# A change to a kernel

A Trainium2 kernel in raw Bass. Each change is traced through the code before it is run; then its result is given, and at the end why.

## The inputs

From the reference program:

~~~python
kernel_name = 'mk_flamingo_gated_d1_seqx_r8_5dbd93'
~~~

The reference program's inputs, by name, type and shape:

~~~text
x: float32 [8, 128, 256]
ctx_2048: float32 [8, 128, 256]
g_xattn: float32 [1]
g_ffn: float32 [1]
L0_xattn_ssm_kernel: float32 [16, 256]
L0_xattn_D: float32 [16]
L0_ffn_w_norm: float32 [256]
L0_ffn_w_router: float32 [256, 32]
L0_ffn_w_gate: float32 [32, 256, 176]
L0_ffn_w_up: float32 [32, 256, 176]
L0_ffn_w_down: float32 [32, 176, 256]
L0_ffn_sw_gate: float32 [256, 704]
L0_ffn_sw_up: float32 [256, 704]
L0_ffn_sw_down: float32 [704, 256]
L0_ffn_w_shared_gate: float32 [256, 1]
~~~

## The kernel

This version passes the check below. Parts that the changes do not touch are left out, as marked.

~~~python
import concourse.bass as bass
from concourse import mybir
from contextlib import ExitStack
F32, F32R, BF16, I32, U32 = mybir.dt.float32, mybir.dt.float32r, mybir.dt.bfloat16, mybir.dt.int32, mybir.dt.uint32
ALU, ACT, AX = mybir.AluOpType, mybir.ActivationFunctionType, mybir.AxisListType
def build(nc, x, ctx, g_xattn, g_ffn, ker, skip, w_norm, w_router, w_gate, w_up, w_down, sw_gate, sw_up,
          sw_down, w_sgate, out, filt_dram, slots_dram, yexp_dram):
    B, P, L = x.shape
    NHEAD = ker.shape[0]
    HD = P // NHEAD
    E, D, F = w_gate.shape
    FS = sw_gate.shape[1]
    TOPK, CAP = 4, 128
    EPS_LN, EPS_RMS = 1e-5, 1e-6
    GB = 2
    G = B // GB
    NB = L // P
    GC = NHEAD * GB * HD
    QH = 4
    UNITS = NB * NHEAD // QH
    HALF = F // 2
    NS = FS // F
    NR = E + 1
    RW, RX = 4, 2
    UN = 2 * RW
    FIRST = 6
    FILL = 2
    ZROWS = E * CAP // P
    SKIP_ROW = 8192.0
    with ExitStack() as es:
        sb = lambda name, shape, dt=F32: es.enter_context(nc.sbuf_tensor(name, shape, dt))
        sem = lambda name: es.enter_context(nc.semaphore(name))
        bank = [es.enter_context(nc.psum_tensor(f"bank{i}", [P, 512], F32)) for i in range(8)]
        ident = sb("ident", [P, P])
        before = sb("before", [P, P], BF16)
# ... lines 36 to 40 left out
        tanh_g = sb("tanh_g", [P, 2])
# ... lines 42 to 68 left out
        arg = sb("arg", [P, B, NR + TOPK])
        onehot = sb("onehot", [P, GB, TOPK, E])
        chosen = sb("chosen", [P, B, E], BF16)
        pick = sb("pick", [P, GB, TOPK, E])
        rowf, dropf = (sb(n, [P, GB, TOPK]) for n in ("rowf", "dropf"))
        pos, posc, kept, wtmp = (sb(n, [P, B, TOPK]) for n in ("pos", "posc", "kept", "wtmp"))
        sumr, rsum, den, rden = (sb(n, [P, B]) for n in ("sumr", "rsum", "den", "rden"))
        row_put = sb("row_put", [P, B * TOPK], I32)
        row_get = sb("row_get", [P, B * TOPK], I32)
        w_tok = sb("w_tok", [P, B, TOPK])
        w_sh = sb("w_sh", [P, B])
# ... lines 80 to 84 left out
        wdn = sb("wdn", [HALF, 2 * RW, 2, D])
        act_g = sb("act_g", [P, 2, F])
        act_u = sb("act_u", [P, 2, F])
        ex = arg
        with ExitStack() as first_use:
            early = lambda name, shape: first_use.enter_context(nc.sbuf_tensor(name, shape, F32))
# ... lines 91 to 101 left out
        ye = toep_flat[:, 2 * RX * D:4 * RX * D].rearrange("p (n d) -> p n d", d=D)
        aT = toep_flat[0:HALF, 4 * RX * D + 4 * P:4 * RX * D + 8 * P].rearrange("p (u c t) -> p u c t", u=2, c=2)
        back = kv[:].rearrange("p g m h n -> p (g m h n)")[:, 0:B * TOPK * D].rearrange("p (t k d) -> p t k d", t=B, k=TOPK)
        def sems(names):
            return [sem(n) for n in names.split()]
        in_filt, in_gates, in_small, in_shared, filt_out, slots_zeroed, rows_put, out_done = sems(
# ... lines 108 to 117 left out
        dve_step, ve_ready, sd_ready, rq_ready, rev_ready, q_ready, t_in, t_out = sems(
            "dve_step ve_ready sd_ready rq_ready rev_ready q_ready t_in t_out")
        kv_ready, kv0_ready, unit_done, unit_read, oT_ready, oT_out = sems("kv_ready kv0_ready unit_done unit_read oT_ready oT_out")
        rv_ask, rv_got, norm_ready, gain_ready, z_ready, base_ready, xnT_out, xnT_ready, logits_done, arg_ready, ex_ready = sems(
            "rv_ask rv_got norm_ready gain_ready z_ready base_ready xnT_out xnT_ready logits_done arg_ready ex_ready")
        chosen_ready, rank_done, route_ready = sems("chosen_ready rank_done route_ready")
        xt_done, x_hi, x_lo, w_hi, w_lo, gu_done, silu_done, a_ready, at_done, at_ready, dn_done, y_ready = sems(
            "xt_done x_hi x_lo w_hi w_lo gu_done silu_done a_ready at_done at_ready dn_done y_ready")
        xs_hi_ready, xs_ready, sgu_done, ssilu_done, sa_ready, sat_done, sat_hi, sat_ready, sdn_done, sy_read = sems(
            "xs_hi_ready xs_ready sgu_done ssilu_done sa_ready sat_done sat_hi sat_ready sdn_done sy_read")
        added, tile_ready = sems("added tile_ready")
        B_OUT = bank[2]
        B_XT = bank[7]
        B_LOG = B_RANK = bank[3]
        UB = [bank[6], bank[0], bank[1], bank[4], bank[5]]
        MORE = UNITS * G // 2
        unit_bank = lambda v: UB[1 + v % 4] if v < MORE else UB[(v - MORE) % 5]
        last_user = lambda v: v - 4 if v < MORE else v - 5
        prep_bank = lambda g, n: bank[2 + 4 * (g % 2) + n]
        def after(eng, semaphore, count, least):
            if not isinstance(count, int) or count >= least:
                eng.wait_ge(semaphore, count)
        block = es.enter_context(nc.Block())
        def w_load(eng, pair, slot):
            two = lambda w: w.rearrange("(n e) r f -> n e r f", e=2)[bass.ds(pair, 1)].rearrange(
                "n e (p c) f -> p (n e) (c f)", c=2)
            eng.dma_start(wgu[:, 2 * slot:2 * slot + 2, 0].rearrange("p e c f -> p e (c f)"), two(w_gate)).then_inc(in_w[slot], 16)
            eng.dma_start(wgu[:, 2 * slot:2 * slot + 2, 1].rearrange("p e c f -> p e (c f)"), two(w_up)).then_inc(in_w[slot], 16)
            eng.dma_start(wdn[:, 2 * slot:2 * slot + 2].rearrange("p e c f -> p e (c f)"), two(w_down)).then_inc(in_w[slot], 16)
# ... lines 147 to 149 left out
        def _(sp):
# ... lines 151 to 181 left out
            def load_rows(pair, slot):
                sp.dma_start(xe[:, 2 * slot:2 * slot + 2], pair_rows(slots_dram, pair)).then_inc(in_xe[slot], 16)
# ... lines 184 to 196 left out
            NP = E // 2
# ... lines 198 to 203 left out
            def store_tile(t):
                sp.dma_start(out[bass.ds(t, 1)].rearrange("o p n -> p (o n)"),
                             x_sb[:, bass.ds(t, 1)].rearrange("p o n -> p (o n)")).then_inc(out_done, 16)
# ... lines 207 to 212 left out
        def products(eng, g, hh, done):
            for m in range(NB):
                half = cT[:, g % 2, m, hh * GC // 2:(hh + 1) * GC // 2].rearrange("p (n i) -> p n i", i=HD)
                n = GC // 2 // HD
                eng.tensor_tensor(
                    kv[:, g % 2, m, hh * NHEAD // 2:(hh + 1) * NHEAD // 2].rearrange("p h (b j i) -> p (h b) j i", b=GB, j=HD),
                    half.unsqueeze(3).broadcast_to((P, n, HD, HD)),
                    half.unsqueeze(2).broadcast_to((P, n, HD, HD)), ALU.mult).then_inc(done, 1)
        @block.gpsimd
        def _(pool):
            nc.gpsimd.memset(ident[:], 0.0).then_inc(pool_step, 1)
            nc.gpsimd.memset(before[:], 0.0).then_inc(pool_step, 1)
            nc.gpsimd.memset(zeros[:], 0.0).then_inc(pool_step, 1)
            nc.gpsimd.memset(ones[:], 1.0).then_inc(consts, 1)
            pool.wait_ge(pool_step, 3)
            nc.gpsimd.affine_select(out=ident[:], in_=ident[:], compare_op=ALU.not_equal, fill=1.0, base=0,
                                    pattern=[[-1, P]], channel_multiplier=1).then_inc(consts, 1)
            nc.gpsimd.affine_select(out=before[:], in_=before[:], compare_op=ALU.is_ge, fill=1.0, base=0,
                                    pattern=[[-1, P]], channel_multiplier=1).then_inc(consts, 1)
            nc.gpsimd.iota(expert_no[:], [[1, E]], base=0, channel_multiplier=0,
                           allow_small_or_imprecise_dtypes=True).then_inc(consts, 1)
            def group_products(g, halves):
                pool.wait_ge(t_out, 4 * g + 2)
                if g >= 2:
                    pool.wait_ge(unit_done, UNITS * (g - 1))
                for hh in halves:
                    products(nc.gpsimd, g, hh, kv_ready)
            def scatter(p):
                pool.wait_ge(route_ready, p + 1)
                for b in range(GB * p, GB * (p + 1)):
                    for k in range(TOPK):
                        c = b * TOPK + k
                        nc.gpsimd.indirect_dma_start(
                            slots_dram, bass.IndirectOffsetOnAxis(ap=row_put[:, c:c + 1], axis=0), z[:, b, :], None,
                            bounds_check=E * CAP - 1, oob_is_err=False).then_inc(rows_put, 16)
            group_products(0, (1,))
            group_products(1, (0, 1))
            group_products(2, (0, 1))
            pool.wait_ge(split_hi, 1)
            nc.gpsimd.tensor_tensor(sgu[1][:].rearrange("p n c f -> p (n c f)"), sgu_raw.rearrange("p n c f -> p (n c f)"),
                                    sgu[0][:].rearrange("p n c f -> p (n c f)").bitcast(F32), ALU.subtract).then_inc(split_lo, 1)
            group_products(3, (0, 1))
            pool.wait_ge(split_hi, 2)
            nc.gpsimd.tensor_tensor(sdn[1][:].rearrange("p s c d -> p (s c d)"), sdn_raw.rearrange("p s c d -> p (s c d)"),
                                    sdn[0][:].rearrange("p s c d -> p (s c d)").bitcast(F32), ALU.subtract).then_inc(split_lo, 1)
            pool.wait_ge(slots_zeroed, 16)
            for p in range(G):
                scatter(p)
            with pool.Fori(0, E // UN) as i:
                for u in range(UN):
                    pool.wait_ge(w_hi, i * UN + (u + 1))
                    nc.gpsimd.tensor_tensor(gu_parts[1][:, u % 2].rearrange("p n c f -> p (n c f)"),
                                            wgu[:, u].rearrange("p n c f -> p (n c f)"),
                                            gu_parts[0][:, u % 2].rearrange("p n c f -> p (n c f)").bitcast(F32), ALU.subtract).then_inc(w_lo, 1)
            for n in range(RX):
                pool.wait_ge(y_out[n], 16 * (E // 2 // RX))
            for t in range(B):
                if t >= 2:
                    pool.wait_ge(in_back[t % 2], 16 * TOPK * (t // 2))
                for k in range(TOPK):
                    c = t * TOPK + k
                    nc.gpsimd.indirect_dma_start(back[:, t, k], None, yexp_dram, bass.IndirectOffsetOnAxis(
                        ap=row_get[:, c:c + 1], axis=0)).then_inc(in_back[t % 2], 16)
        @block.scalar
        def _(act):
            A = nc.scalar.activation
            act.dma_start(skip_sb[:], skip.rearrange("(h o) -> h o", o=1)).then_inc(in_filt, 16)
            def reverse(g):
                act.wait_ge(in_ctx[g], 16)
                if g >= 2:
                    act.wait_ge(t_in, 2 * (g - 2) + 1)
                A(ctx_rev[:, g % 2].rearrange("p b m t -> p (b m) t"),
                  ctx_sb[:, GB * g:GB * (g + 1)].rearrange("p b (m t) -> p (b m) t", m=NB)[:, :, ::-1], ACT.Copy).then_inc(rev_ready, 1)
            def root(n, gs):
                act.wait_ge(ve_ready, n)
                A(sd[:, gs], ve[:, gs], ACT.Sqrt).then_inc(sd_ready, 1)
            def normalise(g):
                act.wait_ge(rq_ready, 2 if g else 1)
                if g >= 2:
                    act.wait_ge(t_in, 2 * (g - 1))
                for j in range(GB):
                    b = GB * g + j
                    A(q_sb[:, g % 2, j], x_sb[:, b], ACT.Identity, bias=nbq[:, b:b + 1], scale=rq[:, b:b + 1]).then_inc(q_ready, 1)
# ... lines 296 to 333 left out
            def roots(p):
                act.wait_ge(rv_ask, 2 * (p + 1))
                A(rv_sd[:], rv_in[:], ACT.Sqrt).then_inc(rv_got, 1)
            def rows(p):
                act.wait_ge(norm_ready, p + 1)
                for j in range(GB):
                    A(z[:, GB * p + j], B_OUT[:, j * L:(j + 1) * L], ACT.Identity, bias=z_bias[:, j:j + 1],
                      scale=rv[:, 1, j:j + 1]).then_inc(z_ready, 1)
            def base(p):
                act.wait_ge(gain_ready, 2 * (p + 1))
                for j in range(GB):
                    A(x_sb[:, GB * p + j], B_OUT[:, j * L:(j + 1) * L], ACT.Identity, bias=b_bias[:, j:j + 1],
                      scale=b_scale[:, j:j + 1]).then_inc(base_ready, 1)
            def rows_T_out(p):
                act.wait_ge(xnT_out, p + 1)
                for c in range(2):
                    A(xnT[:, GB * p:GB * (p + 1), c], B_XT[:].rearrange("p (b c t) -> p b c t", b=GB, c=2)[:, :, c], ACT.Copy,
                      scale=wnc[:, c:c + 1]).then_inc(xnT_ready, 1)
            def exps():
                act.wait_ge(arg_ready, 3)
                A(ex[:], arg[:], ACT.Exp).then_inc(ex_ready, 1)
            def stage(t, u):
                after(act, sgu_done, NS * (t - 1), NS)
                A(xs[0][:, u].rearrange("p c t -> p (c t)"), xnT[:, bass.ds(t, 1)].rearrange("p o c t -> p (o c t)"),
                  ACT.Copy).then_inc(xs_hi_ready, 1)
            def sh_silu(v, u):
                act.wait_ge(sgu_done, v + 1)
                after(act, sa_ready, v - 1, 1)
                A(act_g[:, u], bank[u][:, 0:F], ACT.Silu).then_inc(ssilu_done, 1)
            def sh_aT(v, u):
                act.wait_ge(sat_done, v + 1)
                after(act, sdn_done, v - 1, 1)
                A(aS[0][:, u].rearrange("p c t -> p (c t)"), bank[4 + u][0:HALF, 0:2 * P], ACT.Copy).then_inc(sat_hi, 1)
            def ex_w(e, pair, n):
                slot = n // 2
                if n % 2 == 0:
                    act.wait_ge(in_w[slot], (pair - slot) * (48 // RW) + 48)
                after(act, gu_done, e - 1, 1)
                A(gu_parts[0][:, n % 2].rearrange("p n c f -> p (n c f)"), wgu[:, n].rearrange("p n c f -> p (n c f)"),
                  ACT.Copy).then_inc(w_hi, 1)
# ... lines 374 to 392 left out
            sh_silu(3, 1)
            base(G - 1)
            sh_aT(2, 0)
            for v in range(NS, FILL * NS):
                sh_silu(v, v % 2)
                sh_aT(v - 1, 1 - v % 2)
                if v == NS + 1:
                    stage(FILL, FILL % 2)
                if v in (NS, NS + 2):
                    ex_w((v - NS) // 2, 0, (v - NS) // 2)
            stage(FILL + 1, (FILL + 1) % 2)
            exps()
            sh_aT(FILL * NS - 1, 1)
            def ex_xT(e, u):
                act.wait_ge(xt_done, e + 1)
                after(act, gu_done, e - 1, 1)
                for c in range(2):
                    A(xT_parts[0][:, u, c], bank[2 + u][:, c * P:(c + 1) * P], ACT.Copy, scale=wnc[:, c:c + 1]).then_inc(x_hi, 1)
            def ex_silu(e, u):
                act.wait_ge(gu_done, e + 1)
                if isinstance(e, int) and e < 2:
                    act.wait_ge(sa_ready, FILL * NS)
                else:
                    act.wait_ge(a_ready, e - 1)
                A(act_g[:, u], bank[u][:, 0:F], ACT.Silu).then_inc(silu_done, 1)
            def ex_y(e, pair, n):
                act.wait_ge(dn_done, e + 1)
                slot = n // 2
                after(act, y_out[slot], (pair - slot) * (16 // RX), 1)
                A(ye[:, n], bank[6 + n % 2][:, 0:D], ACT.Copy).then_inc(y_ready, 1)
            def ex_step(t, pair, c, xt=True, gu=True, w=True, y=True):
                if xt:
                    ex_xT(t + 1, (c + 1) % 2)
                if gu:
                    ex_silu(t, c % 2)
                if w:
                    ex_w(t + 2, pair + 1, (c + 2) % UN)
                if y:
                    ex_y(t - 2, pair - 1, (c - 2) % (2 * RX))
# ... lines 432 to 437 left out
            for t in range(E - UN + FIRST, E + 2):
                ex_step(t, t // 2, t % UN, xt=t + 1 < E, gu=t < E, w=False)
                if t == E:
                    act.wait_ge(a_ready, E)
                    sh_silu(FILL * NS, 0)
            for s in range(1, NS):
                v = FILL * NS + s
                sh_silu(v, s % 2)
                sh_aT(v - 1, (s - 1) % 2)
            def sh_tile(t, par, more):
                for s in range(NS):
                    sh_silu(t * NS + s, s % 2)
                    sh_aT(t * NS + (s - 1), (s + 1) % 2)
                    if s == 0 and more:
                        stage(t + 1, 1 - par)
# ... lines 453 to 458 left out
        def _(dve):
            V = nc.vector
            steps = [0]
            def step(ins):
                steps[0] += 1
                ins.then_inc(dve_step, 1)
            def settle():
                dve.wait_ge(dve_step, steps[0])
# ... lines 467 to 470 left out
            def q_stats(g):
                dve.wait_ge(in_x[g], 16)
                for b in range(GB * g, GB * (g + 1)):
                    step(V.bn_stats(stats[:, b], x_sb[:, b]))
            def q_ask(first, last):
                gs = slice(GB * first, GB * (last + 1))
                settle()
                for b in range(gs.start, gs.stop):
                    step(V.bn_aggr(mv[:, b], stats[:, b]))
                settle()
                V.tensor_scalar(ve[:, gs], mv[:, gs, 1], EPS_LN, None, ALU.add).then_inc(ve_ready, 1)
            def q_scales(n, first, last):
                gs = slice(GB * first, GB * (last + 1))
                dve.wait_ge(sd_ready, n)
                step(V.reciprocal(rq[:, gs], sd[:, gs]))
                settle()
                V.scalar_tensor_tensor(out=nbq[:, gs], in0=mv[:, gs, 0], scalar=-1.0, in1=rq[:, gs], op0=ALU.mult,
                                       op1=ALU.mult).then_inc(rq_ready, 1)
# ... lines 489 to 501 left out
            def unit_sum(g, n):
                hq, lb = n // NB, n % NB
                v = UNITS * g + n
                dve.wait_ge(unit_read, v + 1)
                V.tensor_reduce(oT[:, g % 2, lb].rearrange("p (b n) -> p b n", b=GB)[:, :, hq * QH * HD:(hq + 1) * QH * HD],
                                prod[:, v % 3].rearrange("p (b n i) -> p b n i", b=GB, i=HD), AX.X, ALU.add).then_inc(oT_ready, 1)
# ... lines 508 to 548 left out
            def place(p):
                dve.wait_ge(rank_done, p + 1)
                ps = slice(GB * p, GB * (p + 1))
                rank = B_RANK[:, 0:GB * 64].rearrange("p (b n) -> p b n", b=GB)
                step(V.tensor_tensor(pick[:], onehot[:], rank[:, :, 0:E].unsqueeze(2).broadcast_to((P, GB, TOPK, E)), ALU.mult))
                settle()
                step(V.tensor_reduce(pos[:, ps], pick[:], AX.X, ALU.add))
                settle()
                step(V.scalar_tensor_tensor(out=rowf[:], in0=topi[:, ps, 0:TOPK], scalar=float(CAP), in1=pos[:, ps],
                                            op0=ALU.mult, op1=ALU.add))
                step(V.tensor_scalar(dropf[:], pos[:, ps], float(CAP), SKIP_ROW, ALU.is_ge, ALU.mult))
                settle()
                V.tensor_tensor(row_put[:, GB * TOPK * p:GB * TOPK * (p + 1)].rearrange("p (b k) -> p b k", b=GB), rowf[:],
                                dropf[:], ALU.add).then_inc(route_ready, 1)
            def arguments():
                V.tensor_tensor(arg[:, :, 0:E], arg[:, :, 0:E], top[:, :, 0:1].broadcast_to((P, B, E)), ALU.subtract).then_inc(arg_ready, 1)
                V.tensor_scalar(arg[:, :, E:NR], arg[:, :, E:NR], -1.0, None, ALU.mult).then_inc(arg_ready, 1)
                V.tensor_tensor(arg[:, :, NR:], top[:, :, 0:TOPK], top[:, :, 0:1].broadcast_to((P, B, TOPK)),
                                ALU.subtract).then_inc(arg_ready, 1)
            def gather_rows():
                step(V.tensor_scalar(posc[:], pos[:], float(CAP - 1), None, ALU.min))
                step(V.tensor_scalar(kept[:], pos[:], float(CAP), None, ALU.is_lt))
                settle()
                step(V.scalar_tensor_tensor(out=row_get[:].rearrange("p (b k) -> p b k", b=B), in0=topi[:, :, 0:TOPK],
                                            scalar=float(CAP), in1=posc[:], op0=ALU.mult, op1=ALU.add))
            def weights():
                dve.wait_ge(ex_ready, 1)
                step(V.tensor_reduce(sumr[:], ex[:, :, 0:E], AX.X, ALU.add))
                step(V.tensor_scalar(den[:], ex[:, :, E], 1.0, None, ALU.add))
                settle()
                step(V.scalar_tensor_tensor(out=wtmp[:], in0=ex[:, :, NR:], scalar=tanh_g[:, 1:2], in1=kept[:], op0=ALU.mult, op1=ALU.mult))
                step(V.reciprocal(rsum[:], sumr[:]))
                step(V.reciprocal(rden[:], den[:]))
                settle()
                step(V.tensor_scalar(w_sh[:], rden[:], tanh_g[:, 1:2], None, ALU.mult))
                step(V.tensor_tensor(w_tok[:], wtmp[:], rsum[:].unsqueeze(2).broadcast_to((P, B, TOPK)), ALU.mult))
                settle()
            def stage_lo(t, u):
                dve.wait_ge(xs_hi_ready, t + 1)
                V.tensor_tensor(xs[1][:, u].rearrange("p c t -> p (c t)"), xnT[:, bass.ds(t, 1)].rearrange("p o c t -> p (o c t)"),
                                xs[0][:, u].rearrange("p c t -> p (c t)").bitcast(F32), ALU.subtract).then_inc(xs_ready, 1)
            def sh_mul(v, u):
                dve.wait_ge(ssilu_done, v + 1)
                after(dve, sat_done, v - 1, 1)
                V.tensor_tensor(act_u[:, u], act_g[:, u], bank[u][:, F:2 * F], ALU.mult).then_inc(sa_ready, 1)
            def sh_aT(v, u):
                dve.wait_ge(sat_hi, v + 1)
                V.tensor_tensor(aS[1][:, u].rearrange("p c t -> p (c t)"), bank[4 + u][0:HALF, 0:2 * P],
                                aS[0][:, u].rearrange("p c t -> p (c t)").bitcast(F32), ALU.subtract).then_inc(sat_ready, 1)
            def sh_y(t, u):
                dve.wait_ge(sdn_done, t * NS + NS)
                row = x_sb[:, bass.ds(t, 1)].rearrange("p o n -> p (o n)")
                V.scalar_tensor_tensor(out=row, in0=bank[6 + u][:, 0:D], scalar=w_sh[:, bass.ds(t, 1)], in1=row,
                                       op0=ALU.mult, op1=ALU.add).then_inc(sy_read, 1)
            def ex_xT(e, u):
                dve.wait_ge(x_hi, e * 2 + 2)
                for c in range(2):
                    V.scalar_tensor_tensor(out=xT_parts[1][:, u, c], in0=bank[2 + u][:, c * P:(c + 1) * P], scalar=wnc[:, c:c + 1],
                                           in1=xT_parts[0][:, u, c].bitcast(F32), op0=ALU.mult, op1=ALU.subtract).then_inc(x_lo, 1)
# ... lines 608 to 648 left out
            place(G - 1)
            sh_mul(3, 1)
            sh_aT(2, 0)
            for v in range(NS, FILL * NS):
                sh_mul(v, v % 2)
                sh_aT(v - 1, 1 - v % 2)
                if v == NS:
                    arguments()
                if v == NS + 2:
                    gather_rows()
                if v == 2:
                    arguments()
                if v == NS + 1:
                    stage_lo(FILL, FILL % 2)
            stage_lo(FILL + 1, (FILL + 1) % 2)
            sh_aT(FILL * NS - 1, 1)
            ex_xT(0, 0)
            ex_xT(1, 1)
            def ex_mul(e, u):
                dve.wait_ge(silu_done, e + 1)
                after(dve, at_done, e - 1, 1)
                V.tensor_tensor(act_u[:, u], act_g[:, u], bank[u][:, F:2 * F], ALU.mult).then_inc(a_ready, 1)
            def ex_aT(e, u):
                dve.wait_ge(at_done, e + 1)
                after(dve, dn_done, e - 1, 1)
                V.tensor_copy(aT[:, u].rearrange("p c t -> p (c t)"), bank[4 + u][0:HALF, 0:2 * P]).then_inc(at_ready, 1)
            ex_mul(0, 0)
            weights()
            for t in range(1, 4):
                ex_xT(t + 1, (t + 1) % 2)
                ex_mul(t, t % 2)
                ex_aT(t - 1, (t - 1) % 2)
                if t == 1:
                    dve.wait_ge(base_ready, GB * G)
                    for s in range(FILL):
                        sh_y(s, s % 2)
            with dve.Fori(0, (E - 6) // 2) as i:
                for u in range(2):
# ... lines 687 to 691 left out
                ex_mul(t, t % 2)
                ex_aT(t - 1, (t - 1) % 2)
            ex_aT(E - 1, 1)
            def add_row(t, u, k, count=None):
                if k == 0:
                    dve.wait_ge(in_back[u], (t - u) * (16 * TOPK // 2) + 16 * TOPK)
                    if not isinstance(t, int) or t < B - 1:
                        dve.wait_ge(sy_read, t + 1)
                else:
                    dve.wait_ge(added, t * (TOPK - 1) + k if count is None else count)
                row = x_sb[:, bass.ds(t, 1)].rearrange("p o n -> p (o n)")
                last = k == TOPK - 1 and not (isinstance(t, int) and t == B - 1)
                V.scalar_tensor_tensor(out=row, in0=back[:, bass.ds(t, 1), k].rearrange("p o n -> p (o n)"),
                                       scalar=w_tok[:, bass.ds(t, 1), k:k + 1].rearrange("p o k -> p (o k)"),
                                       in1=row, op0=ALU.mult, op1=ALU.add).then_inc(tile_ready if last else added, 1)
            def sh_tile(t, par, more, adds):
                for s in range(NS):
                    sh_mul(t * NS + s, s % 2)
                    sh_aT(t * NS + (s - 1), (s + 1) % 2)
                    if s == 0 and more:
                        stage_lo(t + 1, 1 - par)
                    if s == 1:
                        sh_y(t - 1, 1 - par)
                    adds(s)
            LOOPED = B - FILL - 2
            count_added = [LOOPED * (TOPK - 1)]
            row_done = {}
            def add_late(t, k):
                add_row(t, t % 2, k, row_done.get(t))
                if k < TOPK - 1 or t == B - 1:
                    count_added[0] += 1
                row_done[t] = count_added[0]
            LATE = [[(LOOPED, 0), (LOOPED + 1, 0)]] + [
                [(LOOPED, k), (LOOPED + 1, k), (LOOPED + 2, k - 1)] for k in range(1, TOPK)]
            sh_mul(FILL * NS, 0)
            for s in range(1, NS):
                v = FILL * NS + s
                sh_mul(v, s % 2)
                sh_aT(v - 1, (s - 1) % 2)
            with dve.Fori(0, LOOPED // 2) as i:
                for u in range(2):
                    sh_tile(i * 2 + (FILL + 1 + u), (FILL + 1 + u) % 2, True,
                            lambda s: [add_row(i * 2 + u, u, k) for k in ((), (0,), (1,), (2, 3))[s]])
            sh_tile(B - 1, (B - 1) % 2, False, lambda s: [add_late(t, k) for t, k in LATE[s]])
            for t, k in ((B - 2, 3), (B - 1, 0), (B - 1, 1)):
                add_late(t, k)
            sh_aT(B * NS - 1, 1)
            for t, k in ((B - 1, 2), (B - 1, 3)):
                add_late(t, k)
            dve.wait_ge(added, row_done[B - 1])
            sh_y(B - 1, (B - 1) % 2)
        @block.tensor
        def _(pe):
            T = nc.tensor
            pe.wait_ge(consts, 4)
            def prepare_T(g, n):
                pe.wait_ge(q_ready, GB * (g + 1)) if n else pe.wait_ge(rev_ready, g + 1)
                if g >= 2:
                    pe.wait_ge(t_out, 4 * (g - 2) + 2 * (n + 1))
                for m in range(NB):
                    for j in range(GB):
                        src = q_sb[:, g % 2, j, m * P:(m + 1) * P] if n else ctx_rev[:, g % 2, j, m]
                        last = T.transpose(prep_bank(g, n)[:, (m * GB + j) * P:(m * GB + j + 1) * P], src, ident[:])
                last.then_inc(t_in, 1)
# ... lines 756 to 773 left out
            def out_x(p):
                if p == 0:
                    pe.wait_ge(t_out, 4 * G)
                else:
                    pe.wait_ge(base_ready, GB * p)
                T.matmul(B_OUT[:], ident[:], x_sb[:, GB * p:GB * (p + 1)].rearrange("p b l -> p (b l)"), start=True, stop=False)
# ... lines 780 to 789 left out
            def rows_T(p):
                pe.wait_ge(z_ready, GB * (p + 1))
                for j in range(GB):
                    for c in range(2):
                        last = T.transpose(B_XT[:, (j * 2 + c) * P:(j * 2 + c + 1) * P],
                                           z[:, GB * p + j].rearrange("p (d c) -> p c d", c=2)[:, c], ident[:])
                last.then_inc(xnT_out, 1)
            def logits(p):
                pe.wait_ge(xnT_ready, 2 * (p + 1))
                pe.wait_ge(wr_ready, 1)
                if p:
                    pe.wait_ge(route_ready, p)
                for j in range(GB):
                    for c in range(2):
                        last = T.matmul(B_LOG[:, j * 64:j * 64 + NR], xnT[:, GB * p + j, c], wr[:, c], start=(c == 0), stop=(c == 1))
                last.then_inc(logits_done, 1)
            def ranks(p):
                pe.wait_ge(chosen_ready, p + 1)
                for j in range(GB):
                    b = GB * p + j
                    o = B_RANK[:, j * 64:j * 64 + E]
                    for s in range(b):
                        T.matmul(o, ones[:], chosen[:, s], start=(s == 0), stop=False)
                    last = T.matmul(o, before[:], chosen[:, b], start=(b == 0), stop=True)
                last.then_inc(rank_done, 1)
            PARTS = ((0, 0), (0, 1), (1, 0))
            def sh_gu(v, u, par, s):
                after(pe, sa_ready, v - 1, 1)
                for c in range(2):
                    for n, (a, w) in enumerate(PARTS):
                        last = T.matmul(bank[u][:, 0:2 * F].rearrange("p (n f) -> p n f", n=2), xs[a][:, par, c],
                                        sgu[w][:, :, c, s * F:(s + 1) * F], start=(c == 0 and n == 0), stop=(c == 1 and n == 2))
                last.then_inc(sgu_done, 1)
            def sh_at(v, u):
                pe.wait_ge(sa_ready, v + 1)
                after(pe, sat_ready, v - 1, 1)
                for c in range(2):
                    last = T.transpose(bank[4 + u][0:HALF, c * P:(c + 1) * P],
                                       act_u[:, u].rearrange("p (f c) -> p c f", c=2)[:, c], ident[:])
                last.then_inc(sat_done, 1)
            def sh_dn(t, v, u, par, s):
                pe.wait_ge(sat_ready, v + 1)
                if s == 0:
                    after(pe, sy_read, t - 1, 1)
                for c in range(2):
                    for n, (a, w) in enumerate(PARTS):
                        last = T.matmul(bank[6 + par][:, 0:D], aS[a][:, u, c], sdn[w][:, s, c], start=(s == 0 and c == 0 and n == 0),
                                        stop=(s == NS - 1 and c == 1 and n == 2))
                last.then_inc(sdn_done, 1)
            def sh_unit(t, par, s, first, between=()):
                v = t * NS + s
                if s == 0:
                    pe.wait_ge(xs_ready, t + 1)
                sh_gu(v, s % 2, par, s)
                for step in between:
                    step(G - 1)
                if s >= 1 or not first:
                    sh_at(v - 1, (s - 1) % 2)
                if s >= 2:
                    sh_dn(t, v - 2, s % 2, par, s - 2)
                elif not first:
                    sh_dn(t - 1, v - 2, s % 2, 1 - par, s + 2)
            def sh_end(t, par):
                v = (t + 1) * NS
                sh_dn(t, v - 2, 0, par, NS - 2)
                sh_at(v - 1, 1)
                sh_dn(t, v - 1, 1, par, NS - 1)
            prepare_T(0, 0)
            prepare_T(0, 1)
            prepare_T(1, 0)
# ... lines 860 to 879 left out
            LAST = UNITS * G
# ... lines 881 to 898 left out
            sh_dn(0, 1, 1, 0, 1)
            ranks(G - 1)
            sh_at(2, 0)
            for v in range(NS, FILL * NS):
                sh_unit(v // NS, v // NS % 2, v % NS, False)
            sh_end(FILL - 1, (FILL - 1) % 2)
            def ex_xt(e, pair, n):
                slot = n // 2
                if n % 2 == 0:
                    pe.wait_ge(in_xe[slot], (pair - slot) * (16 // RX) + 16)
                after(pe, x_lo, e * 2 - 2, 1)
                for c in range(2):
                    last = T.transpose(bank[2 + n % 2][:, c * P:(c + 1) * P], xe[:, n].rearrange("p (d c) -> p c d", c=2)[:, c], ident[:])
                last.then_inc(xt_done, 1)
            def ex_gu(e, n):
                u = n % 2
                pe.wait_ge(x_lo, e * 2 + 2)
                pe.wait_ge(w_lo, e + 1)
                if isinstance(e, int) and e < 2:
                    pe.wait_ge(sa_ready, FILL * NS)
                else:
                    pe.wait_ge(a_ready, e - 1)
                for c in range(2):
# ... lines 922 to 925 left out
            def ex_at(e, n):
                u = n % 2
                pe.wait_ge(a_ready, e + 1)
                if isinstance(e, int) and e < 2:
                    pe.wait_ge(sat_ready, FILL * NS)
                else:
                    pe.wait_ge(at_ready, e - 1)
                for c in range(2):
                    last = T.transpose(bank[4 + u][0:HALF, c * P:(c + 1) * P],
                                       act_u[:, u].rearrange("p (f c) -> p c f", c=2)[:, c], ident[:])
                last.then_inc(at_done, 1)
            def ex_dn(e, n):
                u = n % 2
                pe.wait_ge(at_ready, e + 1)
                if isinstance(e, int) and e < 2:
                    pe.wait_ge(sy_read, FILL)
                else:
                    pe.wait_ge(y_ready, e - 1)
                for c in range(2):
                    last = T.matmul(bank[6 + u][:, 0:D], aT[:, u, c], wdn[:, n, c], start=(c == 0), stop=(c == 1))
                last.then_inc(dn_done, 1)
            def ex_step(t, pair, c):
                if not isinstance(t, int) or t + 1 < E:
                    ex_xt(t + 1, pair + (c % 2), (c + 1) % (2 * RX))
                if not isinstance(t, int) or t < E:
                    ex_gu(t, c)
                if not isinstance(t, int) or t >= 2:
                    ex_dn(t - 2, (c - 2) % UN)
                if not isinstance(t, int) or 1 <= t <= E:
                    ex_at(t - 1, (c - 1) % UN)
# ... lines 956 to 961 left out
            for t in range(E - UN + FIRST, E + 1):
                ex_step(t, t // 2, t % UN)
            pe.wait_ge(a_ready, E)
            sh_unit(FILL, FILL % 2, 0, True)
            ex_step(E + 1, (E + 1) // 2, (E + 1) % UN)
            sh_unit(FILL, FILL % 2, 1, True)
            pe.wait_ge(y_ready, E)
            sh_unit(FILL, FILL % 2, 2, True)
            sh_unit(FILL, FILL % 2, 3, True)
            with pe.Fori(0, (B - FILL - 2) // 2) as i:
                for u in range(2):
                    for s in range(NS):
                        sh_unit(i * 2 + (FILL + 1 + u), (FILL + 1 + u) % 2, s, False)
            for s in range(NS):
                sh_unit(B - 1, (B - 1) % 2, s, False)
            sh_end(B - 1, (B - 1) % 2)
_INS = ["x", "ctx_2048", "g_xattn", "g_ffn", "L0_xattn_ssm_kernel", "L0_xattn_D", "L0_ffn_w_norm", "L0_ffn_w_router",
        "L0_ffn_w_gate", "L0_ffn_w_up", "L0_ffn_w_down", "L0_ffn_sw_gate", "L0_ffn_sw_up", "L0_ffn_sw_down",
        "L0_ffn_w_shared_gate"]
def kernel(**inputs):
# ... lines 982 to 988 left out
    for name in _INS:
        a = np.ascontiguousarray(inputs[name])
        arrays[f"in_{name}"] = a
        args.append(nc.dram_tensor(f"in_{name}", a.shape, f32, kind="ExternalInput").ap())
# ... lines 993 to 995 left out
    out = nc.dram_tensor("out", x.shape, f32, kind="ExternalOutput").ap()
    filt = nc.dram_tensor("filt_scratch", (heads, 128 + taps), f32).ap()
    slots = nc.dram_tensor("slots_scratch", (experts * 128, width), f32).ap()
    yexp = nc.dram_tensor("yexp_scratch", (experts * 128, width), f32).ap()
# ... lines 1000 to 1003 left out
~~~

## The check

Each version is built for the chip and then run in the instruction-level simulator with its race detector on. The run must end, and the outputs must be finite and agree with the reference within bounds. A version can fail by a data race, a semaphore race, a deadlock, NaN or inf, wrong values, a read of memory that it has not written, or a refusal by the build. The simulator fills memory that was never written with NaN and refuses most reads of bytes that still belong to an earlier tile.

## Change 1, to the kernel above

~~~diff
--- before.py
+++ after.py
@@ -24,7 +24,8 @@
     RW, RX = 4, 2
     UN = 2 * RW
     FIRST = 6
-    FILL = 2
+    FILL, EXTRA = 2, 2
+    U0 = FILL * NS + EXTRA
     ZROWS = E * CAP // P
     SKIP_ROW = 8192.0
     with ExitStack() as es:
@@ -72,7 +73,7 @@
         pick = sb("pick", [P, GB, TOPK, E])
         rowf, dropf = (sb(n, [P, GB, TOPK]) for n in ("rowf", "dropf"))
         pos, posc, kept, wtmp = (sb(n, [P, B, TOPK]) for n in ("pos", "posc", "kept", "wtmp"))
-        sumr, rsum, den, rden = (sb(n, [P, B]) for n in ("sumr", "rsum", "den", "rden"))
+        sumr, rsum, half_tanh, sigm = (sb(n, [P, B]) for n in ("sumr", "rsum", "half_tanh", "sigm"))
         row_put = sb("row_put", [P, B * TOPK], I32)
         row_get = sb("row_get", [P, B * TOPK], I32)
         w_tok = sb("w_tok", [P, B, TOPK])
@@ -118,8 +119,8 @@
         dve_step, ve_ready, sd_ready, rq_ready, rev_ready, q_ready, t_in, t_out = sems(
             "dve_step ve_ready sd_ready rq_ready rev_ready q_ready t_in t_out")
         kv_ready, kv0_ready, unit_done, unit_read, oT_ready, oT_out = sems("kv_ready kv0_ready unit_done unit_read oT_ready oT_out")
-        rv_ask, rv_got, norm_ready, gain_ready, z_ready, base_ready, xnT_out, xnT_ready, logits_done, arg_ready, ex_ready = sems(
-            "rv_ask rv_got norm_ready gain_ready z_ready base_ready xnT_out xnT_ready logits_done arg_ready ex_ready")
+        rv_ask, rv_got, norm_ready, gain_ready, z_ready, base_ready, xnT_out, xnT_ready, logits_done, arg_ready, ex_ready, half_ready = sems(
+            "rv_ask rv_got norm_ready gain_ready z_ready base_ready xnT_out xnT_ready logits_done arg_ready ex_ready half_ready")
         chosen_ready, rank_done, route_ready = sems("chosen_ready rank_done route_ready")
         xt_done, x_hi, x_lo, w_hi, w_lo, gu_done, silu_done, a_ready, at_done, at_ready, dn_done, y_ready = sems(
             "xt_done x_hi x_lo w_hi w_lo gu_done silu_done a_ready at_done at_ready dn_done y_ready")
@@ -350,8 +351,9 @@
                     A(xnT[:, GB * p:GB * (p + 1), c], B_XT[:].rearrange("p (b c t) -> p b c t", b=GB, c=2)[:, :, c], ACT.Copy,
                       scale=wnc[:, c:c + 1]).then_inc(xnT_ready, 1)
             def exps():
-                act.wait_ge(arg_ready, 3)
-                A(ex[:], arg[:], ACT.Exp).then_inc(ex_ready, 1)
+                act.wait_ge(arg_ready, 2)
+                A(ex[:, :, 0:E], arg[:, :, 0:E], ACT.Exp).then_inc(ex_ready, 1)
+                A(ex[:, :, NR:], arg[:, :, NR:], ACT.Exp).then_inc(ex_ready, 1)
             def stage(t, u):
                 after(act, sgu_done, NS * (t - 1), NS)
                 A(xs[0][:, u].rearrange("p c t -> p (c t)"), xnT[:, bass.ds(t, 1)].rearrange("p o c t -> p (o c t)"),
@@ -393,16 +395,20 @@
             sh_silu(3, 1)
             base(G - 1)
             sh_aT(2, 0)
-            for v in range(NS, FILL * NS):
+            for v in range(NS, U0):
+                if v == NS:
+                    act.wait_ge(chosen_ready, G)
+                    A(half_tanh[:], arg[:, :, E], ACT.Tanh, scale=0.5).then_inc(half_ready, 1)
+                if v == FILL * NS:
+                    stage(FILL + 1, (FILL + 1) % 2)
                 sh_silu(v, v % 2)
                 sh_aT(v - 1, 1 - v % 2)
                 if v == NS + 1:
                     stage(FILL, FILL % 2)
                 if v in (NS, NS + 2):
                     ex_w((v - NS) // 2, 0, (v - NS) // 2)
-            stage(FILL + 1, (FILL + 1) % 2)
             exps()
-            sh_aT(FILL * NS - 1, 1)
+            sh_aT(U0 - 1, 1)
             def ex_xT(e, u):
                 act.wait_ge(xt_done, e + 1)
                 after(act, gu_done, e - 1, 1)
@@ -411,7 +417,7 @@
             def ex_silu(e, u):
                 act.wait_ge(gu_done, e + 1)
                 if isinstance(e, int) and e < 2:
-                    act.wait_ge(sa_ready, FILL * NS)
+                    act.wait_ge(sa_ready, U0)
                 else:
                     act.wait_ge(a_ready, e - 1)
                 A(act_g[:, u], bank[u][:, 0:F], ACT.Silu).then_inc(silu_done, 1)
@@ -419,7 +425,7 @@
                 act.wait_ge(dn_done, e + 1)
                 slot = n // 2
                 after(act, y_out[slot], (pair - slot) * (16 // RX), 1)
-                A(ye[:, n], bank[6 + n % 2][:, 0:D], ACT.Copy).then_inc(y_ready, 1)
+                A(ye[:, n], bank[7][:, 0:D], ACT.Copy).then_inc(y_ready, 1)
             def ex_step(t, pair, c, xt=True, gu=True, w=True, y=True):
                 if xt:
                     ex_xT(t + 1, (c + 1) % 2)
@@ -439,8 +445,8 @@
                 ex_step(t, t // 2, t % UN, xt=t + 1 < E, gu=t < E, w=False)
                 if t == E:
                     act.wait_ge(a_ready, E)
-                    sh_silu(FILL * NS, 0)
-            for s in range(1, NS):
+                    sh_silu(U0, 0)
+            for s in range(EXTRA + 1, NS):
                 v = FILL * NS + s
                 sh_silu(v, s % 2)
                 sh_aT(v - 1, (s - 1) % 2)
@@ -562,7 +568,6 @@
                                 dropf[:], ALU.add).then_inc(route_ready, 1)
             def arguments():
                 V.tensor_tensor(arg[:, :, 0:E], arg[:, :, 0:E], top[:, :, 0:1].broadcast_to((P, B, E)), ALU.subtract).then_inc(arg_ready, 1)
-                V.tensor_scalar(arg[:, :, E:NR], arg[:, :, E:NR], -1.0, None, ALU.mult).then_inc(arg_ready, 1)
                 V.tensor_tensor(arg[:, :, NR:], top[:, :, 0:TOPK], top[:, :, 0:1].broadcast_to((P, B, TOPK)),
                                 ALU.subtract).then_inc(arg_ready, 1)
             def gather_rows():
@@ -571,16 +576,20 @@
                 settle()
                 step(V.scalar_tensor_tensor(out=row_get[:].rearrange("p (b k) -> p b k", b=B), in0=topi[:, :, 0:TOPK],
                                             scalar=float(CAP), in1=posc[:], op0=ALU.mult, op1=ALU.add))
+            def shared_gate():
+                dve.wait_ge(half_ready, 1)
+                step(V.tensor_scalar(sigm[:], half_tanh[:], 0.5, 0.5, ALU.mult, ALU.add))
+                settle()
+                step(V.tensor_scalar(w_sh[:], sigm[:], tanh_g[:, 1:2], None, ALU.mult))
+                settle()
+                dve.wait_ge(base_ready, GB * G)
             def weights():
-                dve.wait_ge(ex_ready, 1)
+                dve.wait_ge(ex_ready, 2)
                 step(V.tensor_reduce(sumr[:], ex[:, :, 0:E], AX.X, ALU.add))
-                step(V.tensor_scalar(den[:], ex[:, :, E], 1.0, None, ALU.add))
                 settle()
                 step(V.scalar_tensor_tensor(out=wtmp[:], in0=ex[:, :, NR:], scalar=tanh_g[:, 1:2], in1=kept[:], op0=ALU.mult, op1=ALU.mult))
                 step(V.reciprocal(rsum[:], sumr[:]))
-                step(V.reciprocal(rden[:], den[:]))
-                settle()
-                step(V.tensor_scalar(w_sh[:], rden[:], tanh_g[:, 1:2], None, ALU.mult))
+                settle()
                 step(V.tensor_tensor(w_tok[:], wtmp[:], rsum[:].unsqueeze(2).broadcast_to((P, B, TOPK)), ALU.mult))
                 settle()
             def stage_lo(t, u):
@@ -649,19 +658,23 @@
             place(G - 1)
             sh_mul(3, 1)
             sh_aT(2, 0)
-            for v in range(NS, FILL * NS):
+            for v in range(NS, U0):
+                if v == FILL * NS:
+                    stage_lo(FILL + 1, (FILL + 1) % 2)
                 sh_mul(v, v % 2)
                 sh_aT(v - 1, 1 - v % 2)
                 if v == NS:
                     arguments()
                 if v == NS + 2:
                     gather_rows()
+                    shared_gate()
+                if v == NS + 3:
+                    sh_y(0, 0)
                 if v == 2:
                     arguments()
                 if v == NS + 1:
                     stage_lo(FILL, FILL % 2)
-            stage_lo(FILL + 1, (FILL + 1) % 2)
-            sh_aT(FILL * NS - 1, 1)
+            sh_aT(U0 - 1, 1)
             ex_xT(0, 0)
             ex_xT(1, 1)
             def ex_mul(e, u):
@@ -679,8 +692,7 @@
                 ex_mul(t, t % 2)
                 ex_aT(t - 1, (t - 1) % 2)
                 if t == 1:
-                    dve.wait_ge(base_ready, GB * G)
-                    for s in range(FILL):
+                    for s in range(1, FILL):
                         sh_y(s, s % 2)
             with dve.Fori(0, (E - 6) // 2) as i:
                 for u in range(2):
@@ -692,53 +704,46 @@
                 ex_mul(t, t % 2)
                 ex_aT(t - 1, (t - 1) % 2)
             ex_aT(E - 1, 1)
-            def add_row(t, u, k, count=None):
+            def add_row(t, u, k, count):
                 if k == 0:
                     dve.wait_ge(in_back[u], (t - u) * (16 * TOPK // 2) + 16 * TOPK)
                     if not isinstance(t, int) or t < B - 1:
                         dve.wait_ge(sy_read, t + 1)
                 else:
-                    dve.wait_ge(added, t * (TOPK - 1) + k if count is None else count)
+                    dve.wait_ge(added, count)
                 row = x_sb[:, bass.ds(t, 1)].rearrange("p o n -> p (o n)")
                 last = k == TOPK - 1 and not (isinstance(t, int) and t == B - 1)
                 V.scalar_tensor_tensor(out=row, in0=back[:, bass.ds(t, 1), k].rearrange("p o n -> p (o n)"),
                                        scalar=w_tok[:, bass.ds(t, 1), k:k + 1].rearrange("p o k -> p (o k)"),
                                        in1=row, op0=ALU.mult, op1=ALU.add).then_inc(tile_ready if last else added, 1)
-            def sh_tile(t, par, more, adds):
+            def sh_tile(t, par, adds):
                 for s in range(NS):
                     sh_mul(t * NS + s, s % 2)
                     sh_aT(t * NS + (s - 1), (s + 1) % 2)
-                    if s == 0 and more:
+                    if s == 0 and t < B - 1:
                         stage_lo(t + 1, 1 - par)
                     if s == 1:
                         sh_y(t - 1, 1 - par)
-                    adds(s)
-            LOOPED = B - FILL - 2
-            count_added = [LOOPED * (TOPK - 1)]
-            row_done = {}
-            def add_late(t, k):
-                add_row(t, t % 2, k, row_done.get(t))
-                if k < TOPK - 1 or t == B - 1:
-                    count_added[0] += 1
-                row_done[t] = count_added[0]
-            LATE = [[(LOOPED, 0), (LOOPED + 1, 0)]] + [
-                [(LOOPED, k), (LOOPED + 1, k), (LOOPED + 2, k - 1)] for k in range(1, TOPK)]
-            sh_mul(FILL * NS, 0)
-            for s in range(1, NS):
+                    add_next(adds[s])
+            left = [(t, k) for t in range(B) for k in range(TOPK)]
+            count_added = [0]
+            def add_next(n):
+                for _ in range(n):
+                    t, k = left.pop(0)
+                    add_row(t, t % 2, k, count_added[0])
+                    if k < TOPK - 1 or t == B - 1:
+                        count_added[0] += 1
+            sh_mul(U0, 0)
+            for s in range(EXTRA + 1, NS):
                 v = FILL * NS + s
                 sh_mul(v, s % 2)
                 sh_aT(v - 1, (s - 1) % 2)
-            with dve.Fori(0, LOOPED // 2) as i:
-                for u in range(2):
-                    sh_tile(i * 2 + (FILL + 1 + u), (FILL + 1 + u) % 2, True,
-                            lambda s: [add_row(i * 2 + u, u, k) for k in ((), (0,), (1,), (2, 3))[s]])
-            sh_tile(B - 1, (B - 1) % 2, False, lambda s: [add_late(t, k) for t, k in LATE[s]])
-            for t, k in ((B - 2, 3), (B - 1, 0), (B - 1, 1)):
-                add_late(t, k)
+            ADDS = ((0, 0, 0, 0), (0, 0, 0, 2), (1, 1, 2, 2), (1, 1, 2, 2), (1, 1, 2, 2))
+            for t, adds in zip(range(FILL + 1, B), ADDS):
+                sh_tile(t, t % 2, adds)
             sh_aT(B * NS - 1, 1)
-            for t, k in ((B - 1, 2), (B - 1, 3)):
-                add_late(t, k)
-            dve.wait_ge(added, row_done[B - 1])
+            add_next(len(left))
+            dve.wait_ge(added, count_added[0])
             sh_y(B - 1, (B - 1) % 2)
         @block.tensor
         def _(pe):
@@ -836,24 +841,21 @@
                         last = T.matmul(bank[6 + par][:, 0:D], aS[a][:, u, c], sdn[w][:, s, c], start=(s == 0 and c == 0 and n == 0),
                                         stop=(s == NS - 1 and c == 1 and n == 2))
                 last.then_inc(sdn_done, 1)
-            def sh_unit(t, par, s, first, between=()):
+            def sh_unit(t, par, s, under_way=2):
                 v = t * NS + s
                 if s == 0:
                     pe.wait_ge(xs_ready, t + 1)
                 sh_gu(v, s % 2, par, s)
-                for step in between:
-                    step(G - 1)
-                if s >= 1 or not first:
+                if under_way > 0:
                     sh_at(v - 1, (s - 1) % 2)
-                if s >= 2:
+                if under_way > 1 and s >= 2:
                     sh_dn(t, v - 2, s % 2, par, s - 2)
-                elif not first:
+                elif under_way > 1:
                     sh_dn(t - 1, v - 2, s % 2, 1 - par, s + 2)
-            def sh_end(t, par):
-                v = (t + 1) * NS
-                sh_dn(t, v - 2, 0, par, NS - 2)
-                sh_at(v - 1, 1)
-                sh_dn(t, v - 1, 1, par, NS - 1)
+            def sh_end(v, t, par, s):
+                sh_dn(t, v - 1, (s - 1) % 2, par, s - 1)
+                sh_at(v, s % 2)
+                sh_dn(t, v, s % 2, par, s)
             prepare_T(0, 0)
             prepare_T(0, 1)
             prepare_T(1, 0)
@@ -899,9 +901,9 @@
             sh_dn(0, 1, 1, 0, 1)
             ranks(G - 1)
             sh_at(2, 0)
-            for v in range(NS, FILL * NS):
-                sh_unit(v // NS, v // NS % 2, v % NS, False)
-            sh_end(FILL - 1, (FILL - 1) % 2)
+            for v in range(NS, U0):
+                sh_unit(v // NS, v // NS % 2, v % NS)
+            sh_end(U0 - 1, FILL, FILL % 2, EXTRA - 1)
             def ex_xt(e, pair, n):
                 slot = n // 2
                 if n % 2 == 0:
@@ -915,7 +917,7 @@
                 pe.wait_ge(x_lo, e * 2 + 2)
                 pe.wait_ge(w_lo, e + 1)
                 if isinstance(e, int) and e < 2:
-                    pe.wait_ge(sa_ready, FILL * NS)
+                    pe.wait_ge(sa_ready, U0)
                 else:
                     pe.wait_ge(a_ready, e - 1)
                 for c in range(2):
@@ -927,7 +929,7 @@
                 u = n % 2
                 pe.wait_ge(a_ready, e + 1)
                 if isinstance(e, int) and e < 2:
-                    pe.wait_ge(sat_ready, FILL * NS)
+                    pe.wait_ge(sat_ready, U0)
                 else:
                     pe.wait_ge(at_ready, e - 1)
                 for c in range(2):
@@ -937,12 +939,12 @@
             def ex_dn(e, n):
                 u = n % 2
                 pe.wait_ge(at_ready, e + 1)
-                if isinstance(e, int) and e < 2:
+                if isinstance(e, int) and e < 1:
                     pe.wait_ge(sy_read, FILL)
                 else:
-                    pe.wait_ge(y_ready, e - 1)
+                    pe.wait_ge(y_ready, e)
                 for c in range(2):
-                    last = T.matmul(bank[6 + u][:, 0:D], aT[:, u, c], wdn[:, n, c], start=(c == 0), stop=(c == 1))
+                    last = T.matmul(bank[7][:, 0:D], aT[:, u, c], wdn[:, n, c], start=(c == 0), stop=(c == 1))
                 last.then_inc(dn_done, 1)
             def ex_step(t, pair, c):
                 if not isinstance(t, int) or t + 1 < E:
@@ -962,19 +964,18 @@
             for t in range(E - UN + FIRST, E + 1):
                 ex_step(t, t // 2, t % UN)
             pe.wait_ge(a_ready, E)
-            sh_unit(FILL, FILL % 2, 0, True)
+            sh_unit(FILL, FILL % 2, EXTRA, 0)
             ex_step(E + 1, (E + 1) // 2, (E + 1) % UN)
-            sh_unit(FILL, FILL % 2, 1, True)
+            for s in range(EXTRA + 1, NS):
+                sh_unit(FILL, FILL % 2, s, 1)
             pe.wait_ge(y_ready, E)
-            sh_unit(FILL, FILL % 2, 2, True)
-            sh_unit(FILL, FILL % 2, 3, True)
             with pe.Fori(0, (B - FILL - 2) // 2) as i:
                 for u in range(2):
                     for s in range(NS):
-                        sh_unit(i * 2 + (FILL + 1 + u), (FILL + 1 + u) % 2, s, False)
+                        sh_unit(i * 2 + (FILL + 1 + u), (FILL + 1 + u) % 2, s)
             for s in range(NS):
-                sh_unit(B - 1, (B - 1) % 2, s, False)
-            sh_end(B - 1, (B - 1) % 2)
+                sh_unit(B - 1, (B - 1) % 2, s)
+            sh_end(B * NS - 1, B - 1, (B - 1) % 2, NS - 1)
 _INS = ["x", "ctx_2048", "g_xattn", "g_ffn", "L0_xattn_ssm_kernel", "L0_xattn_D", "L0_ffn_w_norm", "L0_ffn_w_router",
         "L0_ffn_w_gate", "L0_ffn_w_up", "L0_ffn_w_down", "L0_ffn_sw_gate", "L0_ffn_sw_up", "L0_ffn_sw_down",
         "L0_ffn_w_shared_gate"]
~~~

### Trace

1. The hunks in order.
 - Constants: `FILL, EXTRA = 2, 2`, `U0 = FILL * NS + EXTRA`.
 - SBUF: `den`, `rden` become `half_tanh`, `sigm`. Semaphore `half_ready` is added.
 - ACT: `exps` is split in two and waits `arg_ready` 2. The fill loop runs to U0 with a Tanh of `arg[:, :, E]`, and `stage(3)` moves. `ex_silu` waits U0, `ex_y` reads bank 7 only, and the tail starts at unit U0.
 - DVE: the negation in `arguments` goes and `shared_gate` is added. `weights` is shortened, `sh_y(0)` moves early, and the row additions are unrolled through `add_next`.
 - PE: `sh_unit` and `sh_end` get new signatures. The fill goes to U0, `ex_dn` uses bank 7 and waits `y_ready >= e`, and the tail starts at s=2.

2. Constants. `NS = FS // F` stands above `U0`, so the name exists. Four-entry rows of `adds` and the old `LATE` fit NS=4, and five rows over `range(3, B)` fit B=8, G=4. So U0=10, with units 0..9 before the experts. The two new SBUF tensors have the shapes of the two removed, so space does not change.

3. Who writes `arg[:, :, E]` before the Tanh reads it? ACT waits `chosen_ready >= G`. `choose` is left out. In the printed code, `ranks(p)` overwrites bank 3 (B_LOG = B_RANK) straight after `chosen_ready`, so the logits must have left that bank before the increment. The old `arguments` negated column E in place, so `arg` holds the raw logit. The removed line was a printed later writer of that column, and so was the old `exps` through `ex[:]`; `arguments` now writes 0:E and NR:, and `exps` the same columns. These bytes are disjoint from column E, even while ACT and DVE overlap.

4. Value. Old weight: 1/(1+exp(-z)) times tanh_g. New: 0.5*tanh(z/2)+0.5, times tanh_g. These are equal. `half_tanh`, `sigm` and `w_sh` are each [P, B], and `arg[:, :, E]` is [P, B]. In `shared_gate`, `half_ready` guards the first read and a `settle()` stands before each dependent read, including `w_sh` before `sh_y`. In `weights`, the settle after the reciprocal covers `rsum` and `wtmp`. `ex_ready` 2 covers both exps, and `arg_ready` now gets exactly two increments; the second `if v == 2: arguments()` never fires in range(4, 10).

5. Can ACT or DVE stall on the new waits? `chosen_ready` G is needed by PE `ranks(3)`, which precedes `sh_at(2)`, and ACT has passed `sh_aT(2)` before the Tanh. DVE reaches `shared_gate` at v=6, while ACT issues the Tanh at v=4. `base_ready` 8 comes from `base(G - 1)`, ahead of ACT's loop. No cycle.

6. Units 8 and 9. ACT at v=8 runs `stage(3, 1)`, waiting `sgu_done >= 8`: tile 1's last read of xs parity 1 is unit 7, so it is covered. DVE `stage_lo(3)` waits `xs_hi_ready` 4. PE unit 8: gu(8), at(7), dn(tile 1, unit 6, s=2). Unit 9: gu(9), at(8), dn(unit 7, s=3). `sh_end(9, 2, 0, 1)`: dn(2, unit 8, s=0) waits `sat_ready` 9 and `sy_read` 1, then at(9), then dn(2, unit 9, s=1). ACT `sh_aT(9)` needs `sat_done` 10 and `sdn_done` 8, and unit 7's dn is already issued.

7. Does the early `sh_y(0)` come in time? DVE issues it at v=7, waiting `sdn_done` 4; PE issues dn(0, unit 3) in unit 5. It depends on nothing later, and it releases bank 6 for tile 2's start matmul.

8. Does bank 6 keep tile 2's partial sum through the experts? Printed expert users: gu banks 0/1, xt 2/3, at 4/5, dn 7. The body of `ex_gu` is partly left out, but its silu and multiply read `bank[u]`. By the Trainium skill's PSUM page, a start matmul clears written bits in its own bank only, so bank 7 starts leave bank 6's bits set. Units 10 and 11 have s=2,3 with start False, and accumulate.

9. Bank 7 with a single buffer. dn(0) waits `sy_read` 2, that is `sh_y(1)` having read tile 1's result; DVE issues it at t=1 after `ex_aT(0)`, and PE needs it only in step 2. dn(e) waits `y_ready >= e`, meaning output e-1 is copied. Middle trip: PE step t runs dn(t-2) and needs ACT's `ex_y(t-3)` from ACT step t-1. That ACT step needs xt(t), gu(t-1) and dn(t-3), all issued in PE step t-1. No cycle; last: dn(E-1) needs `ex_y(E-2)`, which ACT issues in step E before `sh_silu(10)`.

10. Entry of the experts. gu for e<2 waits `sa_ready` 10, freeing banks 0/1. at for e<2 waits `sat_ready` 10, freeing 4/5. `ex_mul(0)` rewrites `act_u[:, 0]`, last read by at(8); DVE's `sh_aT(9)` waited `sat_hi` 10, which follows `sat_done` 10. The same wait frees parity 1.

11. Tail. PE waits `a_ready` E, then gu(10) into bank 0. ACT `sh_silu(10)` waits `sgu_done` 11. `ex_step(E + 1)` issues dn(E-1). Then unit 11 with `under_way` 1: gu(11), at(10), no dn. Nothing is missed, since dn(9) came before the experts. at(10) writes bank 4; dn(E-1) had waited `at_ready` E, so the expert read is over. Tile 3, s=0: gu(12), at(11), dn(2, unit 10, parity 0, s=2). s=1: dn(unit 11, s=3), `sdn_done` 12. `y_ready` E is waited before tile 3 starts bank 7. ACT and DVE each run s=3: silu/mul(11), aT(10). Final `sh_end(31, 7, 1, 3)` gives dn(30), at(31), dn(31).

12. Row additions. Tile 3 adds 0, tile 4 adds 2, and tiles 5, 6, 7 add 6 each: 20, with 12 left. Row 0: counts 0, then waits 1, 2, 3; k=3 raises `tile_ready` and leaves the count at 3. Row 1: k=0 makes it 4, and k=1 waits 4. Row 3 begins in tile 6, after `sh_y(3)` at tile 4. Row 6 comes after `sh_y(6)` at tile 7, s=1. Row 7 raises `added` four times: 7*3+4 = 25, waited before `sh_y(7)`. Row 7 skips the `sy_read` wait, but `base_ready` 8 was waited in `shared_gate`. For t=2, `in_back[0]` waits 128, equal to 8 gathers of 16. The gathers do not wait for DVE additions, so delaying them blocks nothing.

13. Removed signatures: might an unseen line call `sh_unit` with `between`, or read `rden`? Printed lines around the gap issue `sh_dn(0, 1, 1, 0, 1)` and `sh_at(2, 0)` by hand, which fits early units written out directly. The gap itself cannot be read. SP's stores are also left out; `tile_ready` still totals 7 and `sy_read` 8.

14. Weighing: no fault is found in the printed lines. The riskiest new access is the long-lived partial sum in bank 6 beside single-buffered bank 7. It is closed by `bank[7]` in `ex_dn` with `pe.wait_ge(y_ready, e)`. The next is the Tanh's read of `arg`, closed by `act.wait_ge(chosen_ready, G)`. The version is expected to pass.

Verdict before the run: it passes the check (chance of passing: 85 in 100).

### Result

The version passed the check.

## Why change 1 passed

A near version deadlocked:

~~~text
DeadlockException: Deadlock detected!
simulate(): machine quiescent with 30 timeline(s) still parked — deadlock:
  core 0 I-1506: parked on SemWait { wait: SyncWait { sync_type: semaphore, id: 184, ant_name: Some("sat_hi"), wait_mode: sem_ge_imm, wait_value: Some(10), wait_reg: None }, receive_overhead_ns: 7 }
  core 0 I-2408: parked on SemWait { wait: SyncWait { sync_type: semaphore, id: 187, ant_name: Some("sy_read"), wait_mode: sem_ge_imm, wait_value: Some(1), wait_reg: None }, receive_overhead_ns: 29 }
[cut]
~~~

From that version to this one (the hunks that bear on the fault; 4 others are left out):

~~~diff
--- before.py
+++ after.py
@@ -396,4 +397,7 @@
             sh_aT(2, 0)
             for v in range(NS, U0):
+                if v == NS:
+                    act.wait_ge(chosen_ready, G)
+                    A(half_tanh[:], arg[:, :, E], ACT.Tanh, scale=0.5).then_inc(half_ready, 1)
                 if v == FILL * NS:
                     stage(FILL + 1, (FILL + 1) % 2)
@@ -574,14 +577,18 @@
                 step(V.scalar_tensor_tensor(out=row_get[:].rearrange("p (b k) -> p b k", b=B), in0=topi[:, :, 0:TOPK],
                                             scalar=float(CAP), in1=posc[:], op0=ALU.mult, op1=ALU.add))
+            def shared_gate():
+                dve.wait_ge(half_ready, 1)
+                step(V.tensor_scalar(sigm[:], half_tanh[:], 0.5, 0.5, ALU.mult, ALU.add))
+                settle()
+                step(V.tensor_scalar(w_sh[:], sigm[:], tanh_g[:, 1:2], None, ALU.mult))
+                settle()
+                dve.wait_ge(base_ready, GB * G)
             def weights():
-                dve.wait_ge(ex_ready, 1)
+                dve.wait_ge(ex_ready, 2)
                 step(V.tensor_reduce(sumr[:], ex[:, :, 0:E], AX.X, ALU.add))
-                step(V.tensor_scalar(den[:], ex[:, :, E], 1.0, None, ALU.add))
                 settle()
                 step(V.scalar_tensor_tensor(out=wtmp[:], in0=ex[:, :, NR:], scalar=tanh_g[:, 1:2], in1=kept[:], op0=ALU.mult, op1=ALU.mult))
                 step(V.reciprocal(rsum[:], sumr[:]))
-                step(V.reciprocal(rden[:], den[:]))
-                settle()
-                step(V.tensor_scalar(w_sh[:], rden[:], tanh_g[:, 1:2], None, ALU.mult))
+                settle()
                 step(V.tensor_tensor(w_tok[:], wtmp[:], rsum[:].unsqueeze(2).broadcast_to((P, B, TOPK)), ALU.mult))
                 settle()
@@ -661,4 +668,7 @@
                 if v == NS + 2:
                     gather_rows()
+                    shared_gate()
+                if v == NS + 3:
+                    sh_y(0, 0)
                 if v == 2:
                     arguments()
@@ -683,6 +693,5 @@
                 ex_aT(t - 1, (t - 1) % 2)
                 if t == 1:
-                    dve.wait_ge(base_ready, GB * G)
-                    for s in range(FILL):
+                    for s in range(1, FILL):
                         sh_y(s, s % 2)
             with dve.Fori(0, (E - 6) // 2) as i:
~~~

The tightest place is `sh_end(U0 - 1, FILL, FILL % 2, EXTRA - 1)`. It issues the down matmul of unit 8 before the transpose of unit 9. Unit 8 is `s == 0` of tile 2, so `after(pe, sy_read, t - 1, 1)` makes PE wait for `sy_read` 1, when tile 0's result has been read out of bank 6.

In the near version both `sh_y` calls stood in the expert loop at `t == 1`, behind DVE's `sh_aT(U0 - 1, 1)`. That call waits for `sat_hi` 10. ACT gives `sat_hi` 10 only after `sat_done` 10, which comes from the transpose of unit 9, queued on PE behind the stalled matmul. The message prints both ends: `sat_hi` 10 at I-1506, whose only waiter in the code is DVE, and `sy_read` 1 at I-2408, likely PE's unit 8 matmul.

Here `if v == NS + 3:` followed by `sh_y(0, 0)` runs at v = 7, before DVE's wait for `sat_hi` 10. It needs `w_sh` early, so `shared_gate` at v = 6 builds it from ACT's Tanh of v = 4, without waiting for `exps()`, and waits for `base_ready`.

The rule comes from the code's waits and the message: a release must not sit, in its engine's program order, behind a wait that the released instruction leads to.

The trace in hindsight. Steps 6 and 7 decided it. Step 6 put unit 8's matmul, with its wait for `sy_read` 1, ahead of at(9). Step 7 placed `sh_y(0)` at v = 7, waiting for `sdn_done` 4, which unit 5 supplies. The trace did not say that a later `sh_y(0)` would close a cycle, and step 14 ranked bank 6 beside bank 7 and the Tanh's read higher.

Step 3 rests on an inference about the left-out `choose`, step 8 on the partly left-out `ex_gu`, and step 13 on unseen callers. The pass settles these for the simulated run; nothing was run on a chip.

To carry over. When prefilled pipeline units reach into a tile that reuses an accumulator bank, check that the read freeing the bank is issued before its own engine waits on anything queued behind the matmul that needs the bank.
